# A change to a kernel

A Trainium2 kernel in Tile. Each change is traced through the code before it is run; then its result is given, and at the end why.

## The inputs

From the reference program:

~~~python
kernel_name = 'mk_conv_preact_d4_conv_nchw96_d9a9c3'
~~~

The reference program's inputs, by name, type and shape:

~~~text
x: float32 [4, 96, 128, 128]
L0_conv_in_proj_w: float32 [192, 96]
L0_conv_conv_w: float32 [96, 1, 3, 3]
L0_conv_conv_b: float32 [96]
L0_conv_x_proj_w: float32 [2, 8, 96]
L0_conv_dt_proj_w: float32 [2, 96, 6]
L0_conv_dt_proj_b: float32 [2, 96]
L0_conv_A_logs: float32 [192, 1]
L0_conv_Ds: float32 [192]
L0_conv_out_norm_w: float32 [96]
L0_conv_out_norm_b: float32 [96]
L0_conv_out_proj_w: float32 [96, 96]
L0_conv_scale_w: float32 [1, 96, 1, 1]
L1_conv_conv0_w: float32 [32, 32, 3, 3]
L1_conv_conv0_b: float32 [32]
L1_conv_conv05_w: float32 [64, 64, 1, 1]
L1_conv_conv05_b: float32 [64]
L1_conv_conv1_w: float32 [64, 64, 1, 1]
L1_conv_conv1_b: float32 [64]
L1_conv_conv2_w: float32 [96, 96, 3, 3]
L1_conv_conv2_b: float32 [96]
L1_conv_alpha_w1: float32 [8, 32]
L1_conv_alpha_b1: float32 [8]
L1_conv_alpha_w2: float32 [1, 8]
L1_conv_alpha_b2: float32 [1]
L1_conv_gfreq_w1: float32 [8, 32]
L1_conv_gfreq_b1: float32 [8]
L1_conv_gfreq_w2: float32 [128, 8]
L1_conv_gfreq_b2: float32 [128]
L1_conv_gsp_w1: float32 [8, 32]
L1_conv_gsp_b1: float32 [8]
L1_conv_gsp_w2: float32 [64, 8]
L1_conv_gsp_b2: float32 [64]
L1_conv_gfft_w1: float32 [8, 32]
L1_conv_gfft_b1: float32 [8]
L1_conv_gfft_w2: float32 [128, 8]
L1_conv_gfft_b2: float32 [128]
L2_conv_weight: float32 [96, 96, 3, 3]
L2_conv_bias: float32 [96]
L2_conv_offset_w: float32 [18, 96, 3, 3]
L2_conv_offset_b: float32 [18]
L2_conv_mask_w: float32 [9, 96, 3, 3]
L2_conv_mask_b: float32 [9]
L3_conv_ln_w: float32 [96]
L3_conv_ln_b: float32 [96]
L3_conv_in_w: float32 [4, 384, 96]
L3_conv_conv_w: float32 [4, 192, 4]
L3_conv_conv_b: float32 [4, 192]
L3_conv_xp_w: float32 [4, 38, 192]
L3_conv_dt_w: float32 [4, 192, 6]
L3_conv_dt_b: float32 [4, 192]
L3_conv_A_log: float32 [4, 192, 16]
L3_conv_Dp: float32 [4, 192]
L3_conv_out_w: float32 [4, 96, 192]
~~~

## The kernel

This version passes the check below. Parts that the changes do not touch are left out, as marked.

~~~python
from contextlib import ExitStack
from types import SimpleNamespace
import numpy as np
import concourse.bass as bass
import concourse.tile as tile
from concourse import mybir
from concourse._compat import with_exitstack
F32 = mybir.dt.float32
F32R = mybir.dt.float32r
I32 = mybir.dt.int32
AF = mybir.ActivationFunctionType
ALU = mybir.AluOpType
# ... lines 13 to 15 left out
C, H, W = 96, 128, 128
L = H * W
CH = 512
# ... lines 19 to 22 left out
DS = 16
R6 = 6
# ... lines 25 to 27 left out
def lanes(ap, n):
    return ap.unsqueeze(2).to_broadcast([ap.shape[0], ap.shape[1], n])
def image(ap):
    return ap.rearrange("c (h w) -> c h w", w=W)
class InOrder:
    def __init__(self, tc, engine):
        self.tc, self.engine, self.last = tc, engine, None
    def __getattr__(self, name):
        op = getattr(self.engine, name)
        def issue(*args, **kw):
            ins = op(*args, **kw).ins
            if self.last is not None:
# ... lines 40 to 52 left out
def run(steps):
    for _ in steps:
        pass
def staggered(jobs, gap):
    jobs = iter(jobs)
    active, wait = [], 0
    while True:
        if wait <= 0:
            job = next(jobs, None)
            if job is not None:
                active.append(job)
                wait = gap
        wait -= 1
        if not active:
            return
        for job in list(active):
            cost = next(job, None)
            if cost is None:
                active.remove(job)
                if not active:
                    wait = 0
            else:
                yield cost
def woven(steps, share, other):
    due = 0.0
    for _ in steps:
        due += share
        while due > 0:
            cost = next(other, None)
            if cost is None:
                due = float("-inf")
            else:
                due -= cost
def paced(steps, pace):
    for cost in steps:
        yield pace * cost
BR = 16
# ... lines 90 to 96 stand in the diff
        self.tc, self.nc, self.a = tc, InOrderEngines(tc), a
    def load(self, pool, src, shape, name, bufs=None):
        t = pool.tile(shape, F32, name=name, tag=name, bufs=bufs)
        self.nc.sync.dma_start(out=t, in_=src)
        return t
    def constants(self, pool):
        a = self.a
        self.ident = self.load(pool, a["k_ident"], [128, 128], "ident")
        self.gavg = self.load(pool, a["k_gavg"], [C, C], "gavg")
        self.cavg = self.load(pool, a["k_cavg"], [C, C], "cavg")
        self.ones = self.load(pool, a["k_ones"], [C, C], "ones")
        self.eps = pool.tile([128, 1], F32, name="eps")
        self.nc.vector.memset(self.eps, 1e-5)
    def plane(self, name, shape=(C, L), dtype=F32):
        return self.dram.tile(list(shape), dtype, name=name, tag=name)
    def stats_tile(self):
        return self.small.tile([C, NCH, 6], F32, name="stats", tag="stats", bufs=4)
    def group_norm(self, stats, psum, tag, bufs=2):
        nc, pool = self.nc, self.small
        mv = pool.tile([C, 2], F32, name="gn_mv", tag="gn_mv", bufs=4)
        nc.vector.bn_aggr(mv, stats.rearrange("c n s -> c (n s)"))
        yield 1.0
        pg = psum.tile([128, CH], F32, name="gn_p", tag=tag, bufs=bufs)
        nc.tensor.matmul(out=pg[:C, 0:1], lhsT=self.gavg, rhs=mv[:, 0:1], start=True, stop=True)
        yield 0.5
        d = pool.tile([C, 4], F32, name="gn_d", tag="gn_d", bufs=4)
        nc.vector.tensor_copy(d[:, 0:1], pg[:C, 0:1])
# ... lines 124 to 131 left out
        nc.scalar.activation(s[:, 2:3], pv[:C, 0:1], AF.Sqrt, bias=self.eps[:C], scale=1.0)
# ... lines 133 to 137 left out
    def rows(self, pool, src, i, bufs=2, pad=0):
# ... lines 139 to 143 left out
    def conv9(self, ps, wt, src, i, g):
# ... lines 145 to 148 left out
        for n, (y, x) in enumerate(taps):
            ra, rb = max(r0, -y), min(r0 + 4, H - y)
            ca, cb = max(0, -x), min(W, W - x)
            at = ra + y - BR * i + 1
            self.nc.tensor.matmul(
                out=p3[:, ra - r0 : rb - r0, ca:cb],
                lhsT=wt[:, (y + 1) * 3 + x + 1, :],
                rhs=s3[:, at : at + rb - ra, ca + x : cb + x],
# ... lines 157 to 161 left out
    def softplus(self, out, tmp, ps, bias):
        nc = self.nc
        nc.scalar.activation(tmp, ps, AF.Abs, bias=bias, scale=1.0)
        nc.scalar.activation(tmp, tmp, AF.Exp, scale=-1.0)
        nc.scalar.activation(tmp, tmp, AF.Ln, bias=1.0, scale=1.0)
        nc.vector.tensor_scalar(out, ps, bias, 0.0, ALU.add, ALU.max)
        nc.gpsimd.tensor_tensor(out, out, tmp, ALU.add)
    def front(self, xin, T):
        T.x1, T.x2 = self.plane("x1"), self.plane("x2")
        yield from self.layer0(xin, T)
        yield from self.layer1(T)
        yield from self.offsets(T)
    def layer0(self, xin, T):
        tc, nc, a = self.tc, self.nc, self.a
        u_d, sz_d, part_d = self.plane("u_d"), self.plane("sz_d"), self.plane("part_d")
        st0, T.st1 = self.stats_tile(), self.stats_tile()
        with tc.tile_pool(name="l0w", bufs=1) as wp, tc.tile_pool(name="l0p", bufs=1, space=PSUM) as ps:
# ... lines 179 to 181 left out
            dtT = self.load(wp, a["l0_dtT"], [R6, 2, C], "l0_dtT")
            woT = self.load(wp, a["l0_woT"], [C, C], "l0_woT")
            xpd = wp.tile([R6, 2, C], F32, name="l0_xpd")
            nc.sync.dma_start(out=xpd, in_=a["L0_conv_x_proj_w"][:, 0:R6, :].rearrange("k r c -> r k c"))
            wc = wp.tile([C, 9, C], F32, name="l0_wc")
            nc.sync.dma_start(out=wc, in_=a["l0_cwT"].unsqueeze(0).to_broadcast([C, 9, C]))
            with tc.tile_pool(name="l0s", bufs=3) as wa:
# ... lines 189 to 195 left out
            nc.vector.tensor_tensor(
                wc, wc, winT[:, 0:C].unsqueeze(1).to_broadcast([C, 9, C]), ALU.mult
            )
            negA = wp.tile([C, 2], F32, name="l0_A")
            nc.scalar.activation(negA, v[:, 3:5], AF.Exp)
# ... lines 201 to 204 left out
            nc.vector.tensor_tensor(center[:, 0, :], self.ident[:C, :C], self.cavg, ALU.subtract)
            nc.vector.tensor_scalar_mul(center[:, 1, :], center[:, 0, :], dsum)
            wd = wp.tile([C, 2, C], F32, name="l0_wd")
            wbc = wp.tile([C, 4, C], F32, name="l0_wbc")
            for k in range(2):
# ... lines 210 to 213 left out
                for n in range(2):
                    nc.vector.tensor_copy(
                        wbc[:, 2 * k + n, :], xpT[:, k, R6 + n : R6 + n + 1].to_broadcast([C, C])
                    )
                yield 0.5
            scale, shift, _ = yield from self.group_norm(st0, ps, "a", 3)
            with tc.tile_pool(name="l0a", bufs=3) as wa:
                def block(i):
# ... lines 222 to 224 left out
                    nc.vector.tensor_scalar(xb[:, cols], xb[:, cols], scale, shift, ALU.mult, ALU.add)
                    yield 1.3
                    for g in range(4):
                        s = slice(BR * i * W + g * CH, BR * i * W + (g + 1) * CH)
                        pc = ps.tile([C, CH], F32, name="l0_pc", tag="a", bufs=3)
                        yield from self.conv9(pc, wc, xb, i, g)
                        u = wa.tile([C, CH], F32, name="l0_u", tag="u")
                        nc.scalar.activation(u, pc, AF.Silu, bias=v[:, 0:1], scale=1.0)
# ... lines 233 to 240 left out
                        nc.scalar.activation(sz, pz, AF.Silu)
                        nc.sync.dma_start(out=sz_d[:, s], in_=sz)
                yield from paced(staggered((block(i) for i in range(NB)), 16), PACE["l0 conv"])
            with tc.tile_pool(name="l0b", bufs=3) as wb:
                nc.scalar.preload_act_table_set(EXP_LN)
                edges = [None, None]
                def scan(k, n):
# ... lines 248 to 259 left out
                    pd = ps.tile([C, CH], F32, name="l0_pd", tag="b", bufs=1)
                    nc.tensor.matmul(out=pd, lhsT=wd[:, k, :], rhs=uc, start=True, stop=True)
                    yield 0.9
                    dl = wb.tile([C, CH], F32, name="l0_dl", tag="dl", bufs=4)
                    tmp = wb.tile([C, CH], F32, name="l0_tmp", tag="tmp")
                    bias = v[:, 1 + k : 2 + k]
                    nc.scalar.activation(tmp, pd, AF.Abs, bias=bias, scale=1.0)
                    nc.scalar.activation(dl, pd, AF.Relu, bias=bias, scale=1.0)
                    nc.scalar.activation(tmp, tmp, AF.Exp, scale=-1.0)
                    nc.scalar.activation(tmp, tmp, AF.Ln, bias=1.0, scale=1.0)
                    nc.gpsimd.tensor_tensor(dl, dl, tmp, ALU.add)
                    pB = ps.tile([C, CH], F32, name="l0_pB", tag="c", bufs=2)
                    nc.tensor.matmul(out=pB, lhsT=wbc[:, 2 * k, :], rhs=uc, start=True, stop=True)
                    yield 1.8
                    dA = wb.tile([C, CH], F32, name="l0_dA", tag="dA")
                    nc.scalar.activation(dA, dl, AF.Exp, scale=negA[:, k : k + 1])
                    du = wb.tile([C, CH], F32, name="l0_du", tag="du")
                    nc.vector.tensor_tensor(du, uc, pB, ALU.mult)
                    yield 0.6
                    nc.gpsimd.tensor_tensor(du, du, dl, ALU.mult)
# ... lines 280 to 282 left out
                    if k == 0:
                        nc.vector.tensor_tensor_scan(
                            h, dA, du, 0.0 if prev is None else prev, ALU.mult, ALU.add
                        )
                        edge = h[:, CH - 1 : CH]
                    else:
                        nc.vector.tensor_tensor_scan(
                            h[:, ::-1], dA[:, ::-1], du[:, ::-1],
                            0.0 if prev is None else prev, ALU.mult, ALU.add,
# ... lines 292 to 294 left out
                    nc.scalar.copy(edges[k], edge)
                    if second:
                        part = self.load(wb, part_d[:, s], [C, CH], "l0_part", 3)
                    pC = ps.tile([C, CH], F32, name="l0_pC", tag="c", bufs=2)
                    nc.tensor.matmul(out=pC, lhsT=wbc[:, 2 * k + 1, :], rhs=uc, start=True, stop=True)
                    yield 1.8
                    nc.vector.tensor_tensor(h, h, pC, ALU.mult)
# ... lines 302 to 308 left out
                    nc.tensor.matmul(out=pm, lhsT=center[:, 0, :], rhs=part, start=False, stop=False)
# ... lines 310 to 314 left out
                    nc.scalar.copy(ct, pm)
# ... lines 316 to 319 left out
                    nc.scalar.activation(sq, pv, AF.Ln, bias=self.eps[:C], scale=1.0)
                    nc.scalar.activation(sq, sq, AF.Exp, scale=-0.5)
                    yield 0.6
                    nc.vector.tensor_tensor(ct, ct, sq, ALU.mult)
                    yield 0.6
                    nc.scalar.activation(ct, ct, AF.Identity, bias=v[:, 8:9], scale=v[:, 7:8])
                    yield 0.6
                    nc.vector.tensor_tensor(ct, ct, sz, ALU.mult)
                    yield 0.6
                    po = ps.tile([C, CH], F32, name="l0_po", tag="a", bufs=3)
                    nc.tensor.matmul(out=po, lhsT=woT, rhs=ct, start=True, stop=True)
                    yield 0.9
                    nc.vector.scalar_tensor_tensor(xc, po, v[:, 9:10], xc, ALU.mult, ALU.add)
# ... lines 333 to 335 left out
                yield from paced(
                    staggered((scan(k, n) for n in range(NCH) for k in range(2)), 2), PACE["l0 scan"]
                )
    def layer1(self, T):
        tc, nc, a = self.tc, self.nc, self.a
        mix_d = [self.plane(f"mix{i}", (4, 32, L)) for i in range(2)]
        cat_d = self.plane("cat_d")
        T.st2 = self.stats_tile()
        with tc.tile_pool(name="l1w", bufs=1) as wp:
# ... lines 345 to 363 left out
            with tc.tile_pool(name="l1p", bufs=1, space=PSUM) as ps:
                with tc.tile_pool(name="l1g", bufs=1) as wg:
                    scale, shift = yield from self.gates(T, wp, wg, ps, w0, wmix, g1, g2)
# ... lines 367 to 374 left out
                for i in range(4):
                    nc.vector.tensor_copy(sc4[32 * i : 32 * i + 32, 0:1], scale[0:32])
                    nc.vector.tensor_copy(sc4[32 * i : 32 * i + 32, 1:2], shift[0:32])
                yield 2.0
                with tc.tile_pool(name="l1a", bufs=2) as wa:
                    def block(i):
# ... lines 381 to 384 left out
                        for k in range(4):
# ... lines 386 to 391 left out
                            if o:
                                none.append((p, 0, o))
                            if o + hi - lo < BR:
                                none.append((p, o + hi - lo, BR))
# ... lines 396 to 399 left out
                        nc.vector.tensor_scalar(xb, xb, scale, shift, ALU.mult, ALU.add)
                        yield 1.1
                        nc.vector.tensor_scalar(xs, xs, sc4[:, 0:1], sc4[:, 1:2], ALU.mult, ALU.add)
# ... lines 403 to 406 left out
                        for g in range(4):
                            s = slice(BR * i * W + g * CH, BR * i * W + (g + 1) * CH)
                            for m, p0 in enumerate((32, 64)):
# ... lines 410 to 418 left out
                                else:
                                    nc.scalar.copy(mx, pm)
# ... lines 421 to 433 left out
                            nc.scalar.activation(c0, pc, AF.Identity, bias=cb0, scale=1.0)
# ... lines 435 to 439 left out
                    yield from paced(staggered((block(i) for i in range(NB)), 10), PACE["l1 mix"])
            with tc.tile_pool(name="l1q", bufs=1, space=PSUM) as ps, tc.tile_pool(
                name="l1t", bufs=2
            ) as wt:
# ... lines 444 to 451 left out
                yield from paced(staggered(images, 4), PACE["l1 spectra"])
            with tc.tile_pool(name="l1r", bufs=2, space=PSUM) as ps, tc.tile_pool(name="l1c", bufs=3) as wa:
                def block2(i):
                    xb, _ = self.rows(wa, cat_d, i)
                    yield 0.1
                    yield 0.1
                    for g in range(4):
# ... lines 459 to 462 left out
                        yield from self.conv9(pc, w2, xb, i, g)
                        nc.vector.scalar_tensor_tensor(xc, pc, cb[:, 1:2], xc, ALU.add, ALU.add)
                        nc.vector.bn_stats(T.st2[:, t, :], xc)
                        nc.sync.dma_start(out=T.x2[:, s], in_=xc)
                yield from paced(staggered((block2(i) for i in range(NB)), 12), PACE["l1 conv2"])
    def gates(self, T, wp, wg, ps, w0, wmix, g1, g2):
# ... lines 469 to 477 left out
        scale, shift, mean = yield from self.group_norm(T.st1, ps, "a")
        gap = wg.tile([C, 1], F32, name="l1_gap")
        nc.vector.tensor_scalar(gap, mean, scale, shift, ALU.mult, ALU.add)
# ... lines 481 to 567 left out
    def spectrum(self, mix, dst, real, o, rs, fd, bias, ps, wt):
# ... lines 569 to 573 left out
        for _ in range(8):
# ... lines 575 to 594 left out
        for j in range(2):
            nc.scalar.activation(
                tB[:, j, :nk], pB[:, j, :nk], AF.Identity,
                bias=bias[:, 32 * j + o : 32 * j + o + 1], scale=1.0,
# ... lines 599 to 631 left out
    def offsets(self, T):
        tc, nc, a = self.tc, self.nc, self.a
        T.quad_d = self.plane("quad_d", ((H - 1) * W, 4 * C))
        T.idx_d = self.plane("idx_d", (128, H * 9), I32)
        T.w4_d = self.plane("w4_d", (128, H * 9 * 4))
        q4 = T.quad_d.rearrange("(y x) e -> x y e", x=W)
        NR = BR + 3
        with tc.tile_pool(name="l2w", bufs=1) as wp, tc.tile_pool(name="l2a", bufs=2) as wa, tc.tile_pool(
            name="l2p", bufs=1, space=PSUM
        ) as ps:
# ... lines 642 to 651 left out
            scale, shift, _ = yield from self.group_norm(T.st2, ps, "a")
            prev = [None]
            def block(i):
# ... lines 655 to 658 left out
                nc.vector.tensor_scalar(xb[:, cols], xb[:, cols], scale, shift, ALU.mult, ALU.add)
# ... lines 660 to 662 left out
                for r in range(0, n + 1, 2):
# ... lines 664 to 670 left out
                    pt = ps.tile([128, 2, 2 * C], F32, name="l2_pt", tag="b", bufs=2)
                    for j in range(k):
                        for x in range(2):
                            c0 = (1 + r + j) * W + x
                            nc.tensor.transpose(
                                pt[:, j, x * C : (x + 1) * C], xb[:, c0 : c0 + W], self.ident[:C, :C]
# ... lines 677 to 679 left out
                    if up > 0:
                        nc.vector.tensor_copy(qt[:, r % 4 : r % 4 + up, 0 : 2 * C], pt[:, :up])
                    if r % 4:
                        nc.scalar.copy(qt[:, 1 : 1 + k, 2 * C : 4 * C], pt[:, :k])
                    else:
                        if r:
                            nc.scalar.copy(last[:, 3, 2 * C : 4 * C], pt[:, 0])
# ... lines 687 to 689 left out
                        if k > 1:
                            nc.scalar.copy(qt[:, 0, 2 * C : 4 * C], pt[:, 1])
# ... lines 692 to 696 left out
                if prev[0] is None:
# ... lines 698 to 704 left out
                for g in range(4):
                    po = ps.tile([123, 4, W], F32, name="l2_po", tag="a", bufs=2)
                    x3 = image(xb[:, :XB])
                    for m, x in enumerate((0, -1, 1)):
                        ca, cb = max(0, -x), min(W, W - x)
                        nc.tensor.matmul(
                            out=po[:, :, ca:cb], lhsT=woff[:, x + 1].rearrange("c y k -> c (y k)"),
# ... lines 712 to 716 left out
                    nc.scalar.activation(os_, po, AF.Identity, bias=boff, scale=1.0)
                    yield 0.1
                    pt = ps.tile([128, 4, 123], F32, name="l2_pu", tag="b", bufs=2)
                    for r in range(4):
                        nc.tensor.transpose(pt[:, r, :], os_[:, r, :], self.ident[:123, :123])
                    yield 0.6
                    nc.vector.tensor_copy(ot[:, 2 + 4 * g : 6 + 4 * g, :], pt)
# ... lines 724 to 727 left out
                nc.vector.tensor_tensor(
                    off[:, :nr], ot[:, r0 : r0 + nr, 0:41], ot[:, r0 + 1 : r0 + 1 + nr, 41:82], ALU.add
                )
                nc.vector.tensor_tensor(off[:, :nr], off[:, :nr], ot[:, r0 + 2 : r0 + 2 + nr, 82:123], ALU.add)
# ... lines 732 to 737 left out
                first, wts = [], []
                for ax in range(2):
# ... lines 740 to 746 left out
                    else:
                        base = bx.unsqueeze(1).to_broadcast([128, nr, 9])
                    nc.vector.tensor_tensor(p3, base, off[:, :nr, 9 * ax : 9 * ax + 9], ALU.add)
# ... lines 750 to 754 left out
                    nc.vector.tensor_tensor(rd, rd, gt, ALU.subtract)
                    nc.vector.tensor_scalar(rd, rd, 0.0, 126.0, ALU.max, ALU.min)
                    nc.vector.tensor_tensor(p, p, rd, ALU.subtract)
# ... lines 758 to 760 left out
                    nc.scalar.activation(wa_, p, AF.Abs)
                    nc.scalar.activation(wa_, wa_, AF.Relu, bias=1.0, scale=-1.0)
                    nc.scalar.activation(wb_, wb_, AF.Abs)
                    nc.scalar.activation(wb_, wb_, AF.Relu, bias=1.0, scale=-1.0)
                    yield 1.0
                    first.append(rd)
                    wts.append((wa_, wb_))
                nc.vector.scalar_tensor_tensor(idx[:, :K9], first[0], float(W), first[1], ALU.mult, ALU.add)
                nc.sync.dma_start(out=T.idx_d[:, row0 * 9 : row0 * 9 + K9], in_=idx[:, :K9])
                yield 0.5
                for m in range(2):
                    wy = wts[0][m]
                    wy3 = wy.rearrange("w (r k) -> w r k", k=9)
                    nc.vector.tensor_tensor(wy3, wy3, mask[:, :nr], ALU.mult)
                    for j in range(2):
                        nc.vector.tensor_tensor(w4[:, :K9, 2 * m + j], wy, wts[1][j], ALU.mult)
# ... lines 777 to 781 left out
            yield from paced(staggered((block(i) for i in range(NB)), 28), PACE["l2 offsets"])
    def gather(self, T, other):
        tc, nc, a = self.tc, self.nc, self.a
        T.x3, T.st3 = self.plane("x3"), self.stats_tile()
        KC = 7
        with tc.tile_pool(name="l2v", bufs=1) as wp, tc.tile_pool(name="l2b", bufs=2) as wb, tc.tile_pool(
            name="l2q", bufs=1, space=PSUM
        ) as ps:
            wk = wp.tile([128, KC, C], F32, name="l2_wk")
            for k in range(9):
                c = 0
                while c < C:
                    at = k * C + c
                    n = min(C - c, 128 - at % 128)
                    nc.sync.dma_start(
                        out=wk[at % 128 : at % 128 + n, at // 128, :], in_=a["l2_wT"][c : c + n, k, :]
# ... lines 798 to 801 left out
            def fetch(g):
# ... lines 803 to 807 left out
                work[g] = SimpleNamespace(idx=idx, w4=w4, xc=xc)
            def weigh(row, m):
# ... lines 810 to 814 left out
                nc.vector.tensor_tensor(gq, gq, lanes(w4, C), ALU.mult)
                nc.vector.tensor_tensor(
                    g3[:, :, 0 : 2 * C], g3[:, :, 0 : 2 * C], g3[:, :, 2 * C : 4 * C], ALU.add
                )
                nc.vector.tensor_tensor(
                    sms[row][:, 3 * m : 3 * m + 3], g3[:, :, 0:C], g3[:, :, C : 2 * C], ALU.add
                )
            def turn(row, m):
# ... lines 823 to 825 left out
                flat = sms[row].rearrange("p k c -> p (k c)")
                pt = ps.tile([128, 4, W], F32, name="l2_pt2", tag="t", bufs=2)
                k = 4 - m
                for j in range(k):
                    at = (4 * m + j) * 128
                    n = min(128, 9 * C - at)
                    nc.tensor.transpose(pt[:n, j, :], flat[:, at : at + n], self.ident)
                if m:
                    nc.scalar.copy(w.sT[:, 4:6, row % 4, :], pt[:, 0:2])
                    nc.scalar.copy(w.sT[:C, 6, row % 4, :], pt[:C, 2])
                else:
                    nc.scalar.copy(w.sT[:, 0:4, row % 4, :], pt)
            def finish(g, part):
                w = work[g]
                if part == 0:
                    w.pc = ps.tile([C, CH], F32, name="l2_pc", tag="t", bufs=2)
                for k in range(part * 2, min(KC, part * 2 + 2)):
# ... lines 843 to 847 left out
                if part == 3:
                    nc.vector.scalar_tensor_tensor(w.xc, w.pc, bk, w.xc, ALU.add, ALU.add)
# ... lines 850 to 874 left out
    def layer3_head(self, T):
        tc, nc = self.tc, self.nc
        T.m = self.plane("m_d")
        with tc.tile_pool(name="l3hp", bufs=2, space=PSUM) as ps, tc.tile_pool(
            name="l3h", bufs=4
        ) as wh:
            mid = (H // 2) * W + W // 2
            xm = self.load(wh, T.x3[:, mid : mid + 1], [C, 1], "l3_xm", 1)
            scale, shift, _ = yield from self.group_norm(T.st3, ps, "a")
            nc.vector.tensor_scalar(xm, xm, scale, shift, ALU.mult, ALU.add)
            cc = wh.tile([C, C], F32, name="l3_cc", tag="cc", bufs=1)
            nc.vector.tensor_copy(cc, xm.to_broadcast([C, C]))
            cs = wh.tile([C, 2], F32, name="l3_cs", tag="cs", bufs=1)
            nc.scalar.activation(cs[:, 0:1], xm, AF.Square)
            yield 1.0
            pn = ps.tile([128, CH], F32, name="l3_pn", tag="a")
            nc.tensor.matmul(out=pn[:C, 0:1], lhsT=self.ones, rhs=cs[:, 0:1], start=True, stop=True)
            nc.scalar.activation(cs[:, 1:2], pn[:C, 0:1], AF.Sqrt)
            yield 1.0
            def piece(t):
                s = slice(t * CH, (t + 1) * CH)
                x = wh.tile([C, CH], F32, name="l3_hx", tag="hx", bufs=6)
# ... lines 897 to 899 left out
                nc.vector.tensor_scalar(x, x, scale, shift, ALU.mult, ALU.add)
                sq = wh.tile([C, CH], F32, name="l3_sq", tag="sq")
# ... lines 902 to 905 left out
                pd = ps.tile([C, CH], F32, name="l3_pd", tag="d", bufs=3)
                nc.tensor.matmul(out=pd, lhsT=cc, rhs=x, start=True, stop=True)
# ... lines 908 to 910 left out
                nc.vector.tensor_scalar(sq, sq, cs[:, 1:2], 1e-6, ALU.mult, ALU.add)
                nc.vector.tensor_scalar_mul(sq, sq, 0.7)
                nc.vector.tensor_tensor(sq, pd, sq, ALU.is_ge)
                yield 1.4
                nc.gpsimd.tensor_tensor(x, x, sq, ALU.mult)
                nc.sync.dma_start(out=T.m[:, s], in_=x)
                yield 0.0
            yield from staggered((piece(t) for t in range(NCH)), 2)
    def transform2(self, src, mat, ps, wt, extra, done):
        nc = self.nc
        s3 = src.rearrange("c (h w) -> h c w", w=W)
        def piece(cb):
            cs = slice(4 * cb, 4 * cb + 4)
            xt = wt.tile([128, 4, W], F32, name="t2_in", tag="in", bufs=4)
            nc.sync.dma_start(out=xt, in_=s3[:, cs, :])
            more = extra(cs)
# ... lines 927 to 934 left out
            nc.scalar.copy(t1, p1)
# ... lines 936 to 940 left out
            done(cs, p2, more)
            yield 0.0
        yield from staggered((piece(cb) for cb in range(C // 4)), 2)
    def layer3(self, T, out):
        tc, nc, a = self.tc, self.nc, self.a
        xd_d, yd_d = self.plane("xd_d"), self.plane("yd_d")
        with ExitStack() as es:
            wp = es.enter_context(tc.tile_pool(name="l3w", bufs=1))
# ... lines 949 to 951 left out
            for q in range(2):
                nc.vector.tensor_tensor(
                    self.pick2[:, :, q, :],
                    lanes(self.ident[:, 32 * q : 32 * q + 32], 64),
                    lanes(self.ident[:, 64 + 32 * q : 96 + 32 * q], 64),
                    ALU.add,
                )
            with tc.tile_pool(name="l3dp", bufs=2, space=PSUM) as ps, tc.tile_pool(
                name="l3d", bufs=2
            ) as wt:
                def put(cs, p2, _):
                    o = wt.tile([128, 4, W], F32, name="l3_xo", tag="out")
                    nc.vector.tensor_copy(o, p2)
                    nc.sync.dma_start(
                        out=xd_d.rearrange("c (h w) -> h c w", w=W)[:, cs, :], in_=o
                    )
                run(self.transform2(T.m, dctT, ps, wt, lambda cs: None, put))
            with tc.tile_pool(name="l3q", bufs=2) as wq, tc.tile_pool(
                name="l3p", bufs=2, space=PSUM
            ) as ps, tc.tile_pool(name="l3b", bufs=2) as wb:
                self.lnv = self.load(wq, a["l3_ln"], [C, 2], "l3_ln", 1)
                nc.scalar.preload_act_table_set(EXP_LN)
                self.pair_scans(xd_d, yd_d, wq, wb, ps)
            with tc.tile_pool(name="l3ip", bufs=2, space=PSUM) as ps, tc.tile_pool(
                name="l3i", bufs=2
            ) as wt:
                x3 = T.x3.rearrange("c (h w) -> h c w", w=W)
                o3 = out.rearrange("c (h w) -> h c w", w=W)
                def take(cs):
                    xr = wt.tile([128, 4, W], F32, name="l3_xr", tag="res", bufs=5)
                    nc.sync.dma_start(out=xr, in_=x3[:, cs, :])
                    return xr
                def put_out(cs, p2, xr):
                    nc.vector.tensor_tensor(xr, xr, p2, ALU.add)
                    nc.sync.dma_start(out=o3[:, cs, :], in_=xr)
                run(self.transform2(yd_d, dct, ps, wt, take, put_out))
    PARTS = (
        ((0, 0, 128, 0),),
        ((0, 0, 64, 128), (1, 64, 64, 0)),
        ((1, 0, 128, 64),),
    )
    def inner_parts(self, j):
        for q, p, n, ch in self.PARTS[j]:
            while n:
                m, c = divmod(ch, C)
                k = min(n, C - c)
                yield q, p, k, m, c
                p, n, ch = p + k, n - k, ch + k
    def scan_constants(self, pool):
        nc, a = self.nc, self.a
        self.al = pool.tile([128, 2, 3, DS], F32, name="l3_al")
        self.vec = pool.tile([128, 2, 3, 3], F32, name="l3_vec")
        for qh in range(2):
            for j in range(3):
                for q, p, n, m, c in self.inner_parts(j):
                    nc.sync.dma_start(
                        out=self.vec[p : p + n, qh, j, :], in_=a["l3_vec"][c : c + n, 2 * qh + q, m, :]
                    )
                    for i in range(0, n, 8):
                        g = (m * C + c + i) // 8
                        nc.sync.dma_start(
                            out=self.al[p + i : p + i + 8, qh, j, :],
                            in_=a["l3_Alog"][2 * qh + q][:, g].rearrange("(e s) -> e s", s=DS),
                        )
# ... lines 1016 to 1021 stand in the diff
        r = n * DS + s
        if j == 1:
            return self.pick2[:, r].rearrange("k q c -> k (q c)")
        r += 32 * (j // 2)
        return self.pick[:, r : r + 1].to_broadcast([128, 128])
    def pair_weights(self, qh, wq):
        nc, a = self.nc, self.a
        win = wq.tile([C, 2, 4 * C], F32, name="l3_win", tag="win")
# ... lines 1030 to 1036 stand in the diff
            nc.sync.dma_start(
                out=wc[:, q], in_=a["l3_cwT"][2 * qh + q].unsqueeze(0).to_broadcast([C, 4, 2 * C])
            )
        for j in range(3):
            for q, p, n, m, c in self.inner_parts(j):
# ... lines 1042 to 1076 stand in the diff
        xq = wb.tile([C, 2, CH + 3], F32, name="l3_xq", tag="xq")
        if self.last is None:
            nc.vector.memset(xq[:, :, 0:3], 0.0)
# ... lines 1080 to 1206 stand in the diff
                T.cout = self.carry = wb.tile([128, 3, DS], F32, name="l3_carry", tag="carry", bufs=4)
            pB = ps.tile([128, CH], F32, name="l3_pB", tag="B", bufs=2)
# ... lines 1209 to 1231 stand in the diff
        def third(n):
# ... lines 1233 to 1259 stand in the diff
    x_all = a["x"].rearrange("b c h w -> b c (h w)")
    o_all = out.rearrange("b c h w -> b c (h w)")
    const = ctx.enter_context(tc.tile_pool(name="const", bufs=1))
    net.small = ctx.enter_context(tc.tile_pool(name="small", bufs=1))
    net.dram = ctx.enter_context(tc.tile_pool(name="dram", bufs=2, space=DRAM))
    net.constants(const)
    net.scan_constants(const)
    n = x_all.shape[0]
    samples = [SimpleNamespace() for _ in range(n)]
    fronts = [net.front(x_all[b], samples[b]) for b in range(n)]
    run(fronts[0])
    for b in range(n):
        other = fronts[b + 1] if b + 1 < n else iter(())
        woven(net.gather(samples[b], other), 1.6, other)
        run(net.layer3_head(samples[b]))
        net.layer3(samples[b], o_all[b])
def eigenvectors(N):
    s = np.zeros(N, dtype=np.float64)
    s[1] = 1.0
    s[N - 1] = 1.0
    idx = (np.arange(N)[:, None] - np.arange(N)[None, :]) % N
    S = s[idx] + np.diag(np.fft.fft(s).real)
    r = N // 2
    even = 1 - N % 2
    P = np.zeros((N, N))
    P[0, 0] = 1.0
    q = 1 / np.sqrt(2)
    for i in range(1, r - even + 1):
        P[i, i] = q
        P[i, N - i] = q
    if even:
        P[r, r] = 1.0
    for i in range(r + 1, N):
        P[i, i] = -q
        P[i, N - i] = q
    CS = P @ S @ P.T
    h = N // 2 + 1
# ... lines 1297 to 1300 left out
    SC2 = P @ np.vstack([vc, np.zeros((N - h, h))])
    SS2 = P @ np.vstack([np.zeros((h, N - h)), vs])
    E = np.zeros((N, N + 1))
    SS2 = np.hstack([SS2, np.zeros((N, 1))])
    E[:, 0 : N + 1 : 2] = SC2
    E[:, 1:N:2] = SS2
    return np.delete(E, N - 1, axis=1).astype(np.float32)
def shape_constants():
# ... lines 1309 to 1314 left out
    k["k_ones"] = np.ones((C, C), f)
# ... lines 1316 to 1329 left out
    sel = np.zeros((C, NG, 8, DS), f)
# ... lines 1331 to 1339 left out
def laid_out(i):
    f = np.float32
    T = np.transpose
# ... lines 1343 to 1357 left out
    vec = np.zeros((C, 2), f)
    vec[:32, 0] = p("conv0_b")
    vec[:, 1] = p("conv2_b")
    g["l1_vec"] = vec
# ... lines 1362 to 1374 left out
    for at, s in ((0, 0), (9, 1)):
        off[at : at + 9] = p("offset_w")[s::2]
        offb[at : at + 9, 0] = p("offset_b")[s::2]
# ... lines 1378 to 1382 left out
    g["l2_b"] = p("bias").reshape(C, 1)
# ... lines 1384 to 1388 left out
    g["l3_dtT"] = T(p("dt_w"), (0, 2, 1))
    g["l3_woT"] = T(p("out_w").reshape(4, C, 2, C), (0, 3, 2, 1))
    g["l3_Alog"] = T(p("A_log").reshape(4, 2 * NG, 8, DS), (0, 2, 3, 1)).reshape(4, 128, 2 * NG)
# ... lines 1392 to 1402 left out
def kernel(**inputs):
    import concourse.bacc as _bacc
    from concourse.bass_utils import run_bass_kernel_spmd as _run
# ... lines 1406 to 1411 left out
~~~

## The check

Each version is built for the chip and then run in the instruction-level simulator with its race detector on. The run must end, and the outputs must be finite and agree with the reference within bounds. A version can fail by a data race, a semaphore race, a deadlock, NaN or inf, wrong values, a read of memory that it has not written, or a refusal by the build. The simulator fills memory that was never written with NaN and refuses most reads of bytes that still belong to an earlier tile. Tile gives a tile its slot at its first write; tiles of one tag take their slots in the order in which the code first writes them, while other ready work may be reordered; a deadlock over slots is found when the kernel is built.

## Change 1, to the kernel above

~~~diff
--- before.py
+++ after.py
@@ -90,7 +90,7 @@
 NB = H // BR
 XB = (BR + 2) * W
 PACE = {
-    "l0 conv": 1.6, "l0 scan": 0.62, "l1 mix": 0.8, "l1 spectra": 1.2, "l1 conv2": 1.7, "l2 offsets": 1.2,
+    "l0 conv": 1.65, "l0 scan": 0.3, "l1 mix": 0.8, "l1 spectra": 1.2, "l1 conv2": 1.65, "l2 offsets": 1.0,
 }
 class Net:
     def __init__(self, tc, a):
@@ -1016,6 +1016,14 @@
         al = self.al.rearrange("p h j s -> p (h j s)")
         nc.scalar.activation(al, al, AF.Exp)
         nc.vector.tensor_scalar_mul(al, al, -1.0)
+        self.rest = pool.tile([64, 2], F32, name="rest")
+        nc.vector.memset(self.rest[:, 0:1], 1.0)
+        nc.vector.memset(self.rest[:, 1:2], 0.0)
+        for r in (12, 44):
+            nc.sync.dma_start(out=self.rest[r : r + 12, 1:2], in_=a["k_ones"][0:12, 0:1])
+        nc.vector.tensor_tensor(
+            self.rest[:, 0:1], self.rest[:, 0:1], self.rest[:, 1:2], ALU.subtract
+        )
         self.pick = pool.tile([128, 64], F32R, name="pick")
         nc.vector.tensor_tensor(self.pick, self.ident[:, 0:64], self.ident[:, 64:128], ALU.add)
     def picked(self, j, n, s):
@@ -1030,7 +1038,7 @@
         wc = wq.tile([C, 2, 4, 2 * C], F32, name="l3_wc", tag="wc")
         xp = wq.tile([128, 3, 38], F32, name="l3_xp", tag="xp")
         wo = wq.tile([128, 3, C], F32, name="l3_wo", tag="wo")
-        wdt = wq.tile([2 * R6, 3, 128], F32, name="l3_wdt", tag="wdt")
+        wdt = wq.tile([64, 3, 128], F32, name="l3_wdt", tag="wdt")
         nc.gpsimd.memset(wdt, 0.0)
         for q in range(2):
             nc.sync.dma_start(out=win[:, q, :], in_=a["l3_winT"][2 * qh + q])
@@ -1042,35 +1050,44 @@
                 nc.sync.dma_start(out=xp[p : p + n, j, :], in_=a["l3_xpT"][2 * qh + q][c : c + n, m, :])
                 nc.sync.dma_start(out=wo[p : p + n, j, :], in_=a["l3_woT"][2 * qh + q][c : c + n, m, :])
             for q, p, n, ch in self.PARTS[j]:
-                nc.sync.dma_start(
-                    out=wdt[R6 * q : R6 * q + R6, j, p : p + n], in_=a["l3_dtT"][2 * qh + q][:, ch : ch + n]
-                )
+                for r in (0, 12, 32, 44):
+                    r += R6 * q
+                    nc.sync.dma_start(
+                        out=wdt[r : r + R6, j, p : p + n], in_=a["l3_dtT"][2 * qh + q][:, ch : ch + n]
+                    )
+        yield 3.0
         for q in range(2):
             nc.vector.tensor_tensor(
                 wc[:, q], wc[:, q], win[:, q, 0 : 2 * C].unsqueeze(1).to_broadcast([C, 4, 2 * C]), ALU.mult
             )
-        wbc = wq.tile([128, 3, 2, 2, 32], F32, name="l3_wbc", tag="wbc")
-        wxd = wq.tile([128, 3, 2, R6], F32, name="l3_wxd", tag="wxd")
-        wD = wq.tile([128, 3, 128], F32, name="l3_wD", tag="wD")
-        nc.gpsimd.memset(wbc, 0.0)
-        nc.gpsimd.memset(wxd, 0.0)
+            yield 1.0
+        wx = wq.tile([128, 3, 96], F32, name="l3_wx", tag="wx")
+        nc.gpsimd.memset(wx, 0.0)
         for j in range(3):
             for q, p, n, _ in self.PARTS[j]:
-                nc.vector.tensor_copy(
-                    wbc[p : p + n, j, :, q, :],
-                    xp[p : p + n, j, R6:].unsqueeze(1).to_broadcast([n, 2, 32]),
-                )
-                nc.vector.tensor_copy(wxd[p : p + n, j, q, :], xp[p : p + n, j, 0:R6])
-            nc.vector.tensor_scalar_mul(wD[:, j, :], self.ident, self.vec[:, qh, j, 2:3])
-        return win, wc, wbc, wxd, wdt, wD, wo
+                nc.vector.tensor_copy(wx[p : p + n, j, 32 * q : 32 * q + 32], xp[p : p + n, j, R6:])
+                for d in range(2):
+                    o = 64 + 12 * d + R6 * q
+                    nc.vector.tensor_copy(wx[p : p + n, j, o : o + R6], xp[p : p + n, j, 0:R6])
+                yield 0.5
+        wh = wq.tile([64, 3, 128], F32R, name="l3_wh", tag="wh")
+        wl = wq.tile([64, 3, 128], F32, name="l3_wl", tag="wl")
+        whf = wh.bitcast(F32)
+        nc.vector.tensor_copy(wh, wdt)
+        nc.vector.tensor_tensor(wl, wdt, whf, ALU.subtract)
+        yield 1.0
+        nc.vector.tensor_scalar(wl, wl, self.rest[:, 1:2], 0.0, ALU.mult, ALU.add)
+        nc.vector.scalar_tensor_tensor(wh, whf, self.rest[:, 0:1], wl, ALU.mult, ALU.add)
+        return win, wc, wx, wh, wo
     def pair_head(self, at, T, wq, wb, ps):
         nc = self.nc
         qh, t = at
+        T.qh = qh
         lnv = self.lnv
         if t == 0:
-            self.wts = self.pair_weights(qh, wq)
+            self.wts = yield from self.pair_weights(qh, wq)
             self.last = None
-        T.wts = win, wc, wbc, wxd, wdt, wD, wo = self.wts
+        T.wts = win, wc, wx, wdt, wo = self.wts
         T.px = slice(qh * HW * W + t * 2 * CH, qh * HW * W + (t + 1) * 2 * CH)
         xc = T.xc = wb.tile([C, 2 * CH], F32, name="l3_xc", tag="xc", bufs=3)
         nc.sync.dma_start(out=xc, in_=T.xd_d[:, T.px])
@@ -1080,127 +1097,176 @@
         else:
             nc.vector.tensor_copy(xq[:, :, 0:3], self.last[:, :, CH : CH + 3])
         self.last = xq
-        yield
-        for i in range(2):
+        yield 1.0
+        def norm(i):
             y = xc[:, i * CH : (i + 1) * CH]
             pm = ps.tile([C, CH], F32, name="cn_m", tag="a")
             nc.tensor.matmul(out=pm, lhsT=self.cavg, rhs=y, start=True, stop=True)
-            yield
+            self.open += 1
+            yield 0.6
             yc = wb.tile([C, CH], F32, name="cn_y", tag="cn_y")
             nc.vector.tensor_tensor(yc, y, pm, ALU.subtract)
+            self.open -= 1
+            yield 0.6
             sq = wb.tile([C, CH], F32, name="cn_s", tag="cn_s")
             nc.scalar.activation(sq, yc, AF.Square)
-            yield
+            yield 0.6
             pv = ps.tile([C, CH], F32, name="cn_v", tag="a")
             nc.tensor.matmul(out=pv, lhsT=self.cavg, rhs=sq, start=True, stop=True)
-            yield
+            self.open += 1
+            yield 0.6
             nc.scalar.activation(sq, pv, AF.Ln, bias=self.eps[:C], scale=1.0)
+            self.open -= 1
+            yield 0.4
             nc.scalar.activation(sq, sq, AF.Exp, scale=-0.5)
+            yield 0.6
             nc.gpsimd.tensor_tensor(yc, yc, sq, ALU.mult)
-            yield
+            yield 0.6
             for q in range(2):
-                nc.vector.tensor_scalar(
+                nc.scalar.activation(
                     xq[:, q, 3 + 256 * i : 3 + 256 * (i + 1)].rearrange("c (r w) -> c r w", w=HW),
                     yc.rearrange("c (r w) -> c r w", w=W)[:, :, q * HW : (q + 1) * HW],
-                    lnv[:, 0:1], lnv[:, 1:2], ALU.mult, ALU.add,
+                    AF.Identity, bias=lnv[:, 1:2], scale=lnv[:, 0:1],
                 )
-        yield
+                yield 0.4
+        yield from staggered((norm(i) for i in range(2)), 1)
         us = T.us = wb.tile([128, 6, CH], F32, name="l3_us", tag="us")
         for j in range(3):
             pu = ps.tile([128, CH], F32, name="l3_pu", tag="a")
+            self.open += 1
             for q, p, n, ch in self.PARTS[j]:
                 for k in range(4):
                     nc.tensor.matmul(
                         out=pu[p : p + n, :], lhsT=wc[:, q, k, ch : ch + n],
                         rhs=xq[:, q, k : k + CH], start=k == 0, stop=k == 3,
                     )
-                    yield
-            nc.scalar.activation(
-                us[:, j, :], pu, AF.Identity, bias=self.vec[:, qh, j, 0:1], scale=1.0
-            )
+                    yield 1.0
             pz = ps.tile([128, CH], F32, name="l3_pz", tag="a")
             for q, p, n, ch in self.PARTS[j]:
                 nc.tensor.matmul(
                     out=pz[p : p + n, :], lhsT=win[:, q, 2 * C + ch : 2 * C + ch + n],
                     rhs=xq[:, q, 3 : 3 + CH], start=True, stop=True,
                 )
-                yield
+                yield 1.0
+            nc.scalar.activation(
+                us[:, j, :], pu, AF.Identity, bias=self.vec[:, qh, j, 0:1], scale=1.0
+            )
+            yield 0.6
             nc.scalar.copy(us[:, 3 + j, :], pz)
-        flat = us.rearrange("p j f -> p (j f)")
-        nc.scalar.activation(flat, flat, AF.Silu)
+            self.open -= 1
+        yield 0.6
+        T.busy = True
+        for j in range(2):
+            part = us[:, 3 * j : 3 * j + 3, :].rearrange("p j f -> p (j f)")
+            nc.scalar.activation(part, part, AF.Silu)
+            yield 1.6
         nc.scalar.preload_act_table_set(EXP_LN)
-        yield
-        pt = ps.tile([128, CH], F32, name="l3_pt", tag="a")
+        T.busy = False
+        pb = ps.tile([128, CH], F32, name="l3_pb", tag="a")
+        self.open += 1
         for j in range(3):
-            nc.tensor.matmul(
-                out=pt[: 2 * R6, :], lhsT=wxd[:, j].rearrange("p q r -> p (q r)"), rhs=us[:, j, :],
-                start=j == 0, stop=j == 2,
-            )
-            yield
-        dt = wb.tile([2 * R6, CH], F32, name="l3_dt", tag="dt")
-        nc.scalar.copy(dt, pt[: 2 * R6, :])
-        pb = ps.tile([128, CH], F32, name="l3_pb", tag="a")
-        for j in range(3):
-            nc.tensor.matmul(
-                out=pb, lhsT=wbc[:, j].rearrange("p d q r -> p (d q r)"), rhs=us[:, j, :],
-                start=j == 0, stop=j == 2,
-            )
-            yield
+            nc.tensor.matmul(out=pb[:96, :], lhsT=wx[:, j, :], rhs=us[:, j, :], start=j == 0, stop=j == 2)
+            yield 1.0
         bc = T.bc = wb.tile([128, CH], F32R, name="l3_bc", tag="bc")
-        nc.scalar.copy(bc, pb)
-        yield
-        nc.vector.tensor_tensor(
-            bc[64:128, :], pb[64:128, :], bc[64:128, :].bitcast(F32), ALU.subtract
-        )
+        dt = wb.tile([64, CH], F32R, name="l3_dt", tag="dt")
+        nc.scalar.copy(dt[0:32, :], pb[64:96, :])
+        yield 0.6
+        nc.scalar.copy(bc[0:64, :], pb[0:64, :])
+        yield 0.6
+        nc.vector.tensor_tensor(dt[32:64, :], pb[64:96, :], dt[0:32, :].bitcast(F32), ALU.subtract)
+        yield 0.6
+        nc.vector.tensor_tensor(bc[64:128, :], pb[0:64, :], bc[0:64, :].bitcast(F32), ALU.subtract)
+        self.open -= 1
+        yield 0.6
         dl = T.dl = wb.tile([128, 3, CH], F32, name="l3_dl", tag="dl")
         du = T.du = wb.tile([128, 3, CH], F32, name="l3_du", tag="du")
-        for j in range(3):
+        def steps(j):
+            bias = self.vec[:, qh, j, 1:2]
             pd = ps.tile([128, CH], F32, name="l3_pd", tag="a")
             nc.tensor.matmul(out=pd, lhsT=wdt[:, j, :], rhs=dt, start=True, stop=True)
-            yield
-            self.softplus(dl[:, j, :], du[:, j, :], pd, self.vec[:, qh, j, 1:2])
+            self.open += 1
+            yield 0.6
+            nc.scalar.activation(du[:, j, :], pd, AF.Abs, bias=bias, scale=1.0)
+            yield 0.4
+            nc.scalar.activation(dl[:, j, :], pd, AF.Relu, bias=bias, scale=1.0)
+            self.open -= 1
+            yield 0.4
+            nc.scalar.activation(du[:, j, :], du[:, j, :], AF.Exp, scale=-1.0)
+            yield 0.4
+            nc.scalar.activation(du[:, j, :], du[:, j, :], AF.Ln, bias=1.0, scale=1.0)
+            yield 0.4
+            nc.gpsimd.tensor_tensor(dl[:, j, :], dl[:, j, :], du[:, j, :], ALU.add)
+            yield 0.6
             nc.gpsimd.tensor_tensor(du[:, j, :], dl[:, j, :], us[:, j, :], ALU.mult)
-            yield
-    def pair_tail(self, T, j, py, wb, ps):
+            yield 0.6
+        for j in range(3):
+            yield from steps(j)
+    def pair_tail(self, T, j, py, ps):
         nc = self.nc
-        if j == 0:
-            T.yz = wb.tile([128, 3, CH], F32, name="l3_yz", tag="yz")
-        nc.vector.tensor_tensor(T.yz[:, j, :], T.us[:, 3 + j, :], py, ALU.mult)
+        y = T.us[:, j, :]
+        nc.vector.scalar_tensor_tensor(y, y, self.vec[:, T.qh, j, 2:3], py, ALU.mult, ALU.add)
+        yield 0.6
+        nc.gpsimd.tensor_tensor(y, y, T.us[:, 3 + j, :], ALU.mult)
+        yield 1.0
         if j < 2:
             return
         wo = T.wts[-1]
-        yield
+        while self.open:
+            yield None
         for q in range(2):
             po = ps.tile([128, CH], F32, name="l3_po", tag="a")
             mine = [(j, p, n) for j in range(3) for g, p, n, _ in self.PARTS[j] if g == q]
             for i, (j, p, n) in enumerate(mine):
                 nc.tensor.matmul(
-                    out=po[:C, :], lhsT=wo[p : p + n, j, :], rhs=T.yz[p : p + n, j, :],
+                    out=po[:C, :], lhsT=wo[p : p + n, j, :], rhs=T.us[p : p + n, j, :],
                     start=i == 0, stop=i == 1,
                 )
-                yield
+                yield 1.0
             dst = T.xc.rearrange("c (h w) -> c h w", w=W)[:, :, q * HW : (q + 1) * HW]
             nc.vector.tensor_tensor(
                 dst, dst, po[:C, :].rearrange("c (h w) -> c h w", w=HW), ALU.add
             )
+            yield 0.6
         nc.sync.dma_start(out=T.yd_d[:, T.px], in_=T.xc)
     def pair_scans(self, xd_d, yd_d, wq, wb, ps):
         nc = self.nc
-        NS, LAG = 4, 4
+        NS, LAG, AHEAD, RATE = 4, 4, 4, 1.4
         tiles = [(qh, t) for qh in range(2) for t in range(LQ // CH)]
-        parts = [SimpleNamespace(xd_d=xd_d, yd_d=yd_d) for _ in tiles]
+        parts = [SimpleNamespace(xd_d=xd_d, yd_d=yd_d, busy=False) for _ in tiles]
         heads = [self.pair_head(at, T, wq, wb, ps) for at, T in zip(tiles, parts)]
-        heads.append(iter(()))
         states = [(i, j, s) for i in range(len(tiles)) for j in range(3) for s in range(DS)]
-        tails = []
-        live = {}
+        N = len(states)
+        tails, ended = [], []
+        decays, live = {}, {}
+        self.open = 0
+        at = SimpleNamespace(head=0, decay=0, due=0.0)
+        def decay(n):
+            i, j, s = states[n]
+            while at.head <= i:
+                step()
+            T = parts[i]
+            dA = decays[n] = wb.tile([128, CH], F32, name="l3_dA", tag="dA", bufs=AHEAD + 2)
+            nc.scalar.activation(dA, T.dl[:, j, :], AF.Exp, scale=self.al[:, T.qh, j, s : s + 1])
+        def step():
+            if tails:
+                cost = next(tails[0], "end")
+                if cost == "end":
+                    tails.pop(0)
+                    return 0.0
+                if cost is not None:
+                    return cost
+            if at.head == len(heads):
+                return float("inf")
+            cost = next(heads[at.head], None)
+            if cost is None:
+                at.head += 1
+                return 0.0
+            return cost
         def first(n):
             i, j, s = states[n]
-            (qh, t), T = tiles[i], parts[i]
+            T = parts[i]
             if j == 0 and s == 0:
-                for _ in heads[i]:
-                    pass
-                if t == 0:
+                if tiles[i][1] == 0:
                     self.carry = wb.tile([128, 3, DS], F32, name="l3_carry", tag="carry", bufs=4)
                     nc.vector.memset(self.carry, 0.0)
                 T.cin = self.carry
@@ -1209,23 +1275,24 @@
             nc.tensor.matmul(out=pB, lhsT=self.picked(j, 0, s), rhs=T.bc, start=True, stop=True)
             pC = ps.tile([128, CH], F32, name="l3_pC", tag="C", bufs=1)
             nc.tensor.matmul(out=pC, lhsT=self.picked(j, 1, s), rhs=T.bc, start=True, stop=True)
-            dA = ps.tile([128, CH], F32, name="l3_dA", tag="dA", bufs=2)
-            nc.scalar.activation(dA, T.dl[:, j, :], AF.Exp, scale=self.al[:, qh, j, s : s + 1])
             cs = wb.tile([128, CH], F32, name="l3_cs", tag="cs", bufs=3)
             nc.scalar.copy(cs, pC)
-            dB = wb.tile([128, CH], F32, name="l3_dB", tag="dB", bufs=3)
+            dB = ps.tile([128, CH], F32, name="l3_dB", tag="dB", bufs=2)
             nc.vector.tensor_tensor(dB, T.du[:, j, :], pB, ALU.mult)
-            live[n] = dA, dB, cs
+            live[n] = dB, cs
         def second(n):
             i, j, s = states[n]
             T = parts[i]
-            dA, dB, cs = live[n]
+            dB, cs = live[n]
             if s % NS == 0:
                 T.h = wb.tile([128, NS, CH], F32, name="l3_h", tag="h", bufs=3)
             hs = T.h[:, s % NS, :]
-            nc.vector.tensor_tensor_scan(hs, dA, dB, T.cin[:, j, s : s + 1], ALU.mult, ALU.add)
-            hc = wb.tile([128, CH], F32, name="l3_hc", tag="hc", bufs=LAG + 1)
+            nc.vector.tensor_tensor_scan(hs, decays.pop(n), dB, T.cin[:, j, s : s + 1], ALU.mult, ALU.add)
+            hc = wb.tile([128, CH], F32, name="l3_hc", tag="hc", bufs=LAG + 2)
             nc.gpsimd.tensor_tensor(hc, hs, cs, ALU.mult)
+            if s % NS == 1:
+                nc.gpsimd.tensor_tensor(hc, hc, live[n - 1], ALU.add)
+                live[n - 1] = None
             if s % NS == NS - 1:
                 nc.scalar.copy(T.cout[:, j, s + 1 - NS : s + 1].unsqueeze(2), T.h[:, :, CH - 1 : CH])
             live[n] = hc
@@ -1233,27 +1300,35 @@
             i, j, s = states[n]
             T = parts[i]
             hc = live.pop(n)
-            if s == 0:
+            if hc is None:
+                return
+            if s == 1:
                 T.py = ps.tile([128, CH], F32, name="l3_py", tag="y", bufs=1)
-                nc.tensor.matmul(out=T.py, lhsT=T.wts[5][:, j, :], rhs=T.us[:, j, :], start=True, stop=False)
-            nc.tensor.matmul(out=T.py, lhsT=self.ident, rhs=hc, start=False, stop=s == DS - 1)
+            nc.tensor.matmul(out=T.py, lhsT=self.ident, rhs=hc, start=s == 1, stop=s == DS - 1)
             if s == DS - 1:
-                tails.append(self.pair_tail(T, j, T.py, wb, ps))
-        for n in range(len(states) + LAG):
-            if n < len(states):
+                ended.append(self.pair_tail(T, j, T.py, ps))
+        for n in range(N + LAG):
+            if n < N:
+                while at.decay < N and at.decay <= n + AHEAD:
+                    ahead = at.head < len(heads) and parts[at.head].busy
+                    if ahead and at.decay > n:
+                        break
+                    decay(at.decay)
+                    at.decay += 1
                 first(n)
-            if 1 <= n <= len(states):
+            if 1 <= n <= N:
                 second(n - 1)
             if n >= LAG:
                 third(n - LAG)
+            at.due += RATE
             if tails:
-                if next(tails[0], self) is self:
-                    tails.pop(0)
-            else:
-                next(heads[min(n, len(states) - 1) // (3 * DS) + 1], None)
-        for tail in tails:
-            for _ in tail:
-                pass
+                at.due = max(at.due, 0.1)
+            while at.due > 0:
+                at.due -= step()
+            tails += ended
+            ended.clear()
+        while tails:
+            step()
 @with_exitstack
 def kernel_body(ctx: ExitStack, tc: tile.TileContext, a: dict, out: bass.AP):
     net = Net(tc, a)
~~~

### Trace

1. Hunks in order.
 - `PACE`: interleave weights only.
 - `scan_constants`: new `rest` [64, 2], with memsets, two DMAs of ones and a subtract.
 - `pair_weights`: `wdt` grows to 64 rows; `wx` [128, 3, 96] replaces `wbc`/`wxd`; `wD` goes; new `wh` (F32R) and `wl`; now a generator.
 - `pair_head`: costs on yields, two staggered norms, the `self.open` counter, `pb[:96]`, `dt` [64, CH] F32R, and softplus unrolled.
 - `pair_tail`: the result goes into `T.us` and `yz` disappears; the tail waits on `self.open`.
 - `pair_scans`: `dA` moves to SBUF with 6 slots, `dB` to PSUM with 2, `hc` gets 6; pairs of `hc` are summed; `step()` is driven by `at.due` and `RATE` 1.4.

2. `rest`. Both columns are memset, then the DMAs put 1.0 in column 1 for rows 12..23 and 44..55 from `k_ones`, set by `np.ones`. Column 0 becomes 1 minus column 1. All 64 rows are written before the first read.

3. Weights. Rows `r + R6*q` for r = 0, 12, 32, 44 are 0..23 and 32..55, and the rest stay zero. `wh` gets the rounded value, `wl` the remainder; the last write keeps high rows 0..11 and 32..43, low rows 12..23 and 44..55. In `wx`, `o = 64 + 12*d + R6*q` gives columns 64..87, so `dt` rows 0..23 hold the high part twice and 32..55 the low part twice. All four cross products appear. The five returned values match `win, wc, wx, wdt, wo`.

4. Operands. `dt[32:64]` reads `pb[64:96]` from PSUM and `dt[0:32]` from SBUF, one PSUM input. The scan reads `dA` in SBUF and `dB` in PSUM, again one. In the pair code GpSimd touches `wdt`, `wx`, `yc`, `sq`, `hc`, `hs`, `cs`, `dl`, `du` and `us`, all SBUF; the Trainium skill's PSUM page forbids it PSUM, and none is given. Banks: a 2, B 2, C 1, dB 2, y 1, total 8.

5. Sum of pairs. At s = 1, `hc` adds `live[n-1]`, but `s % NS == 1` holds only for s = 1, 5, 9, 13; the other states go through `third` singly. `start=s == 1` opens the group, state 0 is None and returns, and state 15 stops it. The sum is complete.

6. `dA` slots. At iteration n, decays up to n+4 are emitted before `second(n-1)`, so n-1..n+4 are live, six tiles for `bufs=AHEAD + 2`. The slot for n+4 is that of n-2, read in iteration n-1. This fits exactly.

7. Tag a under `self.open`. The norms run one step apart, each pm or pv read soon after its matmul. In the `us` loop the counter drops and rises again with no yield between j values, so a waiting tail sees zero only after j = 2. While `po` is in use, `step()` serves the tail first. No third tile of tag a is opened by the tail itself.

8. How far may heads run ahead? Before, the index `min(n, ...) // (3 * DS) + 1` bound the head to the current tile plus one. Now `step()` ends with `next(heads[at.head], None)` and `at.head += 1`, bounded only by `len(heads)`. The tiles `us`, `dl` and `du` come from `l3b`, `bufs=2`. Can head 2 write `us` while part 0 is still wanted?

9. Cost of a head with t > 0: 1.0 for the load; two norms of 4.8 make 9.6; the `us` loop 5.6 + 10.6 + 5.6 = 21.8; then 0.6; Silu 3.2; pb 3.0; copies and subtracts 2.4; three `steps` of 3.4 make 10.2. Total 51.8. A tail for j = 0 or 1 costs 1.6.

10. Tile 0. `decay(0)` runs head 0 without charging `due`. After iteration n, at least 1.4*(n+1) has been spent. Tail j = 0 enters at n = 19 and j = 1 at n = 35, together 3.2. Head 1 plus both is 55.0, passed at n = 39 (56.0). No test stops head 2 from starting there. The forced loop in `decay` waits only for head 1, already finished by n = 44.

11. Head 2 reaches its first `us` write after 1.0 + 9.6 + 4 + 1 = 15.6, total 70.6. By n = 50 the budget is 71.4, so the `us[:, 0, :]` activation is emitted at n = 50 at latest. State 47 reaches `third` at n = 51; `ended` joins `tails` after that iteration's steps, so the j = 2 tail of part 0 is emitted from n = 52 on.

12. The third `us` tile therefore needs the slot of part 0, whose later readers are the j = 2 `scalar_tensor_tensor`, the gate multiply and the `po` matmuls with `rhs=T.us[...]`. Could the engines get round it? `InOrder` keeps `self.last` and links each instruction to the previous one on its engine (the linking lines are left out, but the class name and `last` show the chain). The scalar queue stands at the `us` write. Behind it is `nc.scalar.copy(cs, pC)` of n = 51. At n = 52 the `pC` matmul, tag C, `bufs=1`, needs pC of n = 51 released by that copy, so TensorE stands there. The `po` matmuls come after it on TensorE.

13. The cycle closes: scalar `us` write for part 2, waiting for `po` of part 0; `po` behind pC 52; pC 52 waiting for the cs copy of n = 51; that copy behind the `us` write. A spare slot would break it, but parts 0 and 1 hold both, and part 1 is in use by the states from 48 on.

14. Weighing: values, operand rules and banks close. The slot cycle rests on fixed costs and emission order, so it would be met on every schedule that keeps the engine chains. It should be found when the kernel is built, as a deadlock over slots. The remaining doubt lies in the unseen linking lines.

Verdict before the run: it deadlocks (chance of passing: 12 in 100).

### Result

The version deadlocked.

~~~text
DeadlockException: Deadlock detected!
Tile l3_xc_25183 (needed by I-25184, InstDMACopy from kernel.py::1093) is waiting for a slot of tag 'xc' of pool 'l3b' (bufs=3); all of that tag's slots are held by l3_xc_23646, l3_xc_23769, l3_xc_24441.
Tile l3_us_24573 (needed by I-24640, InstActivation from kernel.py::38) is waiting for a slot of tag 'us' of pool 'l3b' (bufs=2); all of that tag's slots are held by l3_us_23676, l3_us_23899.
Tile l3_pu_24642 (needed by I-24643, InstMatmult from kernel.py::38) is waiting for a slot of tag 'a' of pool 'l3p' (bufs=2); all of that tag's slots are held by l3_pu_24574, l3_pz_24623.
If the tiles on a line above must be live at the same time, raise bufs= for their tag or give some of them another tag.
  line 1484, in kernel: build(nc, arrays, inputs["x"].shape)
  line 1476, in build: with tile.TileContext(nc) as tc:
~~~

## Trying a fix

Steps 10 to 13 found it: `l3_us_24573` waits behind `l3_us_23676` and `l3_us_23899`, while `l3_pu_24642` waits behind `l3_pu_24574` and `l3_pz_24623`, stranded before the blocked activation. A repair must emit the tail of part i-2 before head i writes `us`.

~~~diff
--- before.py
+++ after.py
@@ -1229,9 +1229,10 @@
             yield 0.6
         nc.sync.dma_start(out=T.yd_d[:, T.px], in_=T.xc)
+        T.done = True
     def pair_scans(self, xd_d, yd_d, wq, wb, ps):
         nc = self.nc
         NS, LAG, AHEAD, RATE = 4, 4, 4, 1.4
         tiles = [(qh, t) for qh in range(2) for t in range(LQ // CH)]
-        parts = [SimpleNamespace(xd_d=xd_d, yd_d=yd_d, busy=False) for _ in tiles]
+        parts = [SimpleNamespace(xd_d=xd_d, yd_d=yd_d, busy=False, done=False) for _ in tiles]
         heads = [self.pair_head(at, T, wq, wb, ps) for at, T in zip(tiles, parts)]
         states = [(i, j, s) for i in range(len(tiles)) for j in range(3) for s in range(DS)]
@@ -1258,4 +1259,6 @@
             if at.head == len(heads):
                 return float("inf")
+            if at.head > 1 and not parts[at.head - 2].done:
+                return at.due
             cost = next(heads[at.head], None)
             if cost is None:
~~~

Head i now starts only after the last tail of part i-2, so both readers and store precede the third `us` write. Returning `at.due` ends that iteration's steps without the infinite debt. That tail cannot stall on `self.open`, because head i-1 is finished and head i has not begun. It ends well before `decay` forces head i at n = 48*i - 4, so no endless loop is expected. Hidden numerical faults remain the main risk. Chance of passing: 85 in 100.

The patched version passed the check.

The pass confirms that the slot cycle is gone (simulator only, not a chip). Holding all of head i adds more order than needed: only its `us` loop must wait, from its first `pu` matmul on. A hold at the `us` write itself would leave `pu` and `pz` on both tag `a` slots, one of which `po` needs. It gives up overlap of that head's load and norms with the earlier tail. "both readers" is short: the multiply-add, gate multiply and `po` matmuls all read `us`. "Steps 10 to 13 found it" overlooks that steps 12 and 13 stop TensorE at the wrong matmul. "A repair must" is too strong: a third slot for `us`, the spare slot of step 13 and the `bufs=` of the message, would open this cycle too; that was not run.

## Why change 1 failed

The budget arithmetic of steps 9 to 11 stands, but the cycle closes earlier than step 13 has it. The `us` activation brings the total to 71.2, still below 71.4, so the copy of `pz` and the next `pu` matmul are issued by iteration 50 too. That matmul needs a tag `a` slot, whose readers are the blocked activation and the copy behind it. TensorE therefore stops there, ahead of the pC matmuls of 51 and 52 and of part 0's `po` matmuls.

The deciding rule, from code and message: a slot's last readers must not stand behind the writer that needs the slot, whether by an engine's order, by the order of first writes within a tag, or through waits on other engines.

Before the change, the index in `next(heads[min(n, ...)])` kept head 2 from starting before n = 48, and the `else` advanced no head while a tail was queued. Part 0's last tail thus went out before head 2 reached `us`.

On a chip. The build stops while the instructions are being ordered, so no program exists and nothing reaches a chip.

The trace in hindsight. The verdict before the run was right. Step 8 raised the deciding question and steps 9 to 11 settled it; their 51.8, 70.6 and 71.4 recount correctly.

In step 12, "so TensorE stands there" (pC of n = 52) is false, and in step 13 "pC 52 waiting for the cs copy" is not the link met. The trace stopped counting at the `us` activation, one yield short of the matmul that blocks.

Step 12 rested on the left-out `InOrder` lines. The stall fits such chains but does not need them: `po` is of tag `a` too, and tiles of one tag are first written in code order, so part 0's `po` could not pass the blocked `pu` in any case. The doubt of step 14 therefore did not bear on the result. The patched version passed, so no fault that the patch leaves in place stood behind this one in the check.

To carry over. When a generator may issue work for later tiles ahead of the current one, add up the yields to find the iteration at which it first writes a tile beyond `bufs`, and compare that with the iteration at which the oldest tile's last reader is issued. A later reader deadlocks where an engine's order, a tag's order or a wait puts it behind that write.
